# A change to a kernel

A Trainium2 kernel in raw Bass. Each change is traced through the code before it is run; then its result is given, and at the end why.

## The inputs

From the reference program:

~~~python
kernel_name = 'mk_decoder_preln_d2_seqx_r8_0beab3'
~~~

The reference program's inputs, by name, type and shape:

~~~text
x: float32 [4, 256, 256]
ctx_2048: float32 [4, 256, 256]
L0_attn_weight_qkv: float32 [384, 256]
L0_attn_weight_proj: float32 [256, 256]
L0_ffn_w1: float32 [1024, 256]
L0_ffn_w2: float32 [256, 1024]
L1_attn_W_dq: float32 [256, 64]
L1_attn_W_uq: float32 [64, 256]
L1_attn_q_ln_g: float32 [64]
L1_attn_q_ln_b: float32 [64]
L1_attn_W_dkv: float32 [256, 64]
L1_attn_W_ukv: float32 [64, 512]
L1_attn_kv_ln_g: float32 [64]
L1_attn_kv_ln_b: float32 [64]
L1_attn_W_o: float32 [256, 256]
L1_xattn_Wq: float32 [256, 256]
L1_xattn_bq: float32 [256]
L1_xattn_Wkv: float32 [256, 512]
L1_xattn_bkv: float32 [512]
L1_xattn_Wp: float32 [256, 256]
L1_xattn_bp: float32 [256]
L1_ffn_w_cls: float32 [64, 256]
L1_ffn_bias: float32 [64]
L1_ffn_w_gate_up: float32 [32, 256, 256]
L1_ffn_w_down: float32 [32, 128, 256]
~~~

## The kernel

This version passes the check below. Parts that the changes do not touch are left out, as marked.

~~~python
import concourse.bass as bass
from concourse import mybir
from contextlib import ExitStack
F32 = mybir.dt.float32
BF16 = mybir.dt.bfloat16
I16 = mybir.dt.int16
F16 = mybir.dt.float16
U32 = mybir.dt.uint32
ALU = mybir.AluOpType
ACT = mybir.ActivationFunctionType
AX = mybir.AxisListType
P = 128
NB, SEQ, D = 4, 256, 256
NT = NB * SEQ // P
KD = D // P
H, HD = 16, 16
FF = 1024
KF = FF // P
LOW = 64
NE, NROUTE, TOPK, CAP = 32, 64, 8, 128
DUMP = NB * SEQ
ROWS = DUMP + CAP
WS, EG = 16, 8
YB, LAG5 = 8, 8
LIST_AT = [0, 0, 0, 8]
WARM5 = {0: 4, 2: 2, 6: 12, 12: 2}
EARLY = 6
STEPS_B = 31
ROWLEAD = 7
COMBINE = (2, 6, 10, 14, 18, 22, 26, 29, 30, 31)
SCATTER = [e for e in range(NE) if e not in COMBINE]
ROW = D + NE
ROUND = 12582912.0
INT_AS_F16 = 2.0 ** 24
NEG = -1.0e30
LN255 = 5.541263545158426
EPS = 1e-5
PARITY_ORDER = [0, 2, 4, 6, 1, 3, 5, 7]
IN_ORDER = list(range(NT))
def decoder_kernel(nc, x_in, ctx_in, ctxT_in, wqkvT_in, wprojT_in, w1T_in, w2T_in, wdq_in, wuq_in, qg_in, qb_in,
# ... lines 41 to 43 left out
    with es:
        def sb(name, shape, dt=F32):
            return es.enter_context(nc.sbuf_tensor(name, shape, dt))
        def sem(name):
            return es.enter_context(nc.semaphore(name))
        x_rows = nc.dram_tensor("x_rows", [ROWS, ROW], F32, kind="Internal").ap()
        sums = [nc.dram_tensor(f"sums{i}", [ROWS, D], F32, kind="Internal").ap() for i in range(2)]
        ps = es.enter_context(nc.psum_tensor("ps", [P, 8, 512], F32))
        X = sb("X", [P, NT, D])
        XN = sb("XN", [P, NT, D])
        XT = sb("XT", [P, KD, NT * P])
        AT = sb("AT", [P, NT, D])
# ... lines 56 to 94 left out
        A = sb("A", [P, 16384])
# ... lines 96 to 108 left out
        CN = A[:, 15360:16384].rearrange("p (t c) -> p t c", t=NT)
        CNT = XN[:, 0:4, :].rearrange("p t c -> p (t c)")
# ... lines 111 to 115 left out
        WG = A[:, 0:512 * WS].rearrange("p (s k c) -> p s k c", s=WS, k=KD)
        WD = A[:, 8192:8192 + 256 * WS].rearrange("p (s c) -> p s c", s=WS)
        XE = A[:, 12288:12288 + 8 * ROW].rearrange("p (s c) -> p s c", s=8)
        XET = A[:, 14592:15104].rearrange("p (s k c) -> p s k c", s=2, k=KD)
        SG = AT[:, 0, :].rearrange("p (s c) -> p s c", s=2)
        HE = AT[:, 1, :].rearrange("p (s c) -> p s c", s=2)
        YE = XN
        SUM = A[:, 0:2 * NT * D].rearrange("p (a t c) -> p a t c", a=2, t=NT)
        big16 = big[:, :].bitcast(F16)
        token6 = big16[:, 0:DUMP]
        HOT = big[:, 512:1536].bitcast(BF16).rearrange("p (i t) -> p i t", i=2)
        YP = big[:, 1536:2304].bitcast(BF16).rearrange("p (i a c) -> p i a c", i=2, a=3)
        REST = big[:, 2304:2304 + D]
        slotf = big[:, 2560:2560 + NE]
        SC = sb("SC", [P, 8, 4, H])
# ... lines 131 to 143 left out
        QX = sb("QX", [P, NT, D], BF16)
        QXT = A[:, 4096:4352].bitcast(BF16).rearrange("p (s k c) -> p s k c", s=2, k=KD)
# ... lines 146 to 149 left out
        QH = A[:, 2048:3072].bitcast(BF16).rearrange("p (s c) -> p s c", s=2)
        QHT = A[:, 3072:4096].bitcast(BF16).rearrange("p (s k c) -> p s k c", s=2, k=KF)
# ... lines 152 to 155 left out
        KV = sb("KV", [P, NT, 2 * D])
# ... lines 157 to 166 left out
        VABS = XT[:, :, :].rearrange("p k c -> p (k c)").rearrange("p (t c) -> p t c", t=NT)
        svb = AT[:, 4:6, :].rearrange("p t (a c) -> p (t a) c", a=2)
        svrow = AT[:, 6:8, :].rearrange("p t (a c) -> p (t a) c", a=2)
        VI = sb("VI", [P, NT, D], F16)
# ... lines 171 to 174 left out
        QT5_words = ctx_sb[:, :, :].rearrange("p t c -> p (t c)").bitcast(U32).rearrange("p (s j e c) -> p s j e c", s=2, j=H // 2, e=2)
# ... lines 176 to 178 left out
        QR5_words = kv_flat[:, 0:1024].bitcast(U32).rearrange("p (s j c) -> p s j c", s=2, j=H // 2)
        QR5 = kv_flat[:, 0:1024].bitcast(BF16).rearrange("p (s j c) -> p s j c", s=2, j=H // 2)
        nm5 = sb("nm5", [P, 4])
# ... lines 182 to 222 left out
        S = {n: sem(n) for n in names}
# ... lines 224 to 228 left out
        LATER = 16 * (H * NT // YB)
        ye_added = [sem(f"ye_added{i}") for i in range(2)]
        block = es.enter_context(nc.Block())
        def kv_bank(t):
            return 4 + t % 2
        def row(ap):
            return ap.partition_broadcast(P)
        G4 = NB * 4
        SETS4 = (4, 6, 2)
        SUB_READY, P_READY = 10, 13
        W_SCRATCH = [A[:, 8192 + 2048 * i:10240 + 2048 * i] for i in range(2)]
        SLOTS4 = [("o", u) for u in range(5)] + [("wo", 1)] + [("o", u) for u in range(5, 8)] + [("xT", 1)] + [("o", 8), ("o", 9), ("q5", 1)] + [("o", u) for u in range(10, G4)]
        def bank4(kind, u):
            return SLOTS4.index((kind, u)) % 2
        def m4_cols(b):
            return b // 2 * SEQ
        def wait_bank4(eng, kind, u):
            i = SLOTS4.index((kind, u))
            if i >= 2:
                before, w = SLOTS4[i - 2]
                eng.wait_ge(S[{"o": "oq4_ready", "wo": "xo_ready", "xT": "x4T_ready", "q5": "uq5_ready"}[before]], w + 1)
        U5 = H * NT
        LAST5 = (U5 - 2, U5 - 1)
        LN_ORDER = [("q", 0), ("q", 1)]
        for q in range(NT + 1):
            LN_ORDER += [("q", q + 2)] * (q + 2 < NT) + [("r", q - 1)] * (q >= 1)
        def ln(kind, t):
            return LN_ORDER.index((kind, t)) + 1
        def at_unit(n, h):
            q, rest = (n - LAG5) // H, (n - LAG5) % H
            return q if n >= LAG5 and rest == h else None
        STEP_ORDER = [("v", t) for t in range(NT)] + [("k", t) for t in range(NT)]
        for s in range(NT + 2):
            STEP_ORDER += [(kind, s - i) for i, kind in enumerate(("scale", "rest", "last")) if 0 <= s - i < NT]
        ROUND_ORDER = []
        for s in range(NT + 1):
            ROUND_ORDER += [("v_up", s)] * (s < NT) + [("v_int", s - 1)] * (s >= 1)
        for s in range(NT + 3):
            ROUND_ORDER += [(kind, s - i) for kind, i in (("k_up", 0), ("part0", 1), ("k_int", 0), ("part1", 2), ("part2", 3)) if 0 <= s - i < NT]
        def stepped(kind, t):
            return STEP_ORDER.index((kind, t)) + 1
        def rounded(kind, t):
            return ROUND_ORDER.index((kind, t)) + 1
        AT_H, WO_H, WP_H, X4_H, Q5_H, X5_H, LG_H = 2, 4, 6, 8, 10, 12, 14
        ROWS_H, SUMS_H = 13, 15
        SIDE5 = []
        for q in range(NT + 1):
            done, ahead = q >= 1, q + 2 < NT
            SIDE5 += [("at", q - 1)] * done + [("wo", q + 2)] * ahead + [("wp", q - 1)] * done + [("x4", q + 2)] * ahead
            SIDE5 += [("q5", q + 2)] * ahead + [("x5", q - 1)] * done + [("lg", q - 1)] * done
        SIDE_READ = {"at": "at5T_ready", "wp": "xp_ready", "wo": "xo_ready", "x5": "x5T_ready", "x4": "x4T_ready", "lg": "lg_ready", "q5": "uq5_ready"}
        def wait_side_read(eng, i):
            if 0 <= i < len(SIDE5):
                kind, t = SIDE5[i]
                eng.wait_ge(S[SIDE_READ[kind]], t + 1)
        PBIAS = list(range(LAG5, U5))
        def wait_bias(eng, n):
            if n in PBIAS:
                eng.wait_ge(S["pbias5_ready"], PBIAS.index(n) + 1)
            else:
                eng.wait_ge(S["bias5_ready"], n + 1 - sum(m <= n for m in PBIAS))
        def ye_count(e):
            return e + 1 + sum(c <= e for c in COMBINE)
        def wait_scattered(eng, e):
            j = SCATTER.index(e)
            eng.wait_ge(ye_added[j % 2], 16 * (j // 2 + 1))
        def load_sum(eng, i, c):
            done = sums_loaded[c] if i == (len(SCATTER) - 1) % 2 else wg_loaded[c]
            eng.dma_start(SUM[:, i, 2 * c:2 * c + 2, :], sums[i][c * 2 * P:(c + 1) * 2 * P, :].rearrange("(t p) d -> p t d", p=P)).then_inc(done, 16)
        def wait_pos(eng, semaphore, count):
            if not isinstance(count, int) or count > 0:
                eng.wait_ge(semaphore, count)
        def qkv_heads(t, lo, n):
            return qkv[:, t, :].rearrange("p (g c) -> p g c", g=4)[:, :, lo:lo + n]
        def score_products(eng, e, j, done, queries=range(4), keys=None):
            for iq in queries:
                eng.wait_ge(S["qkv_ready"], 2 * iq + j + 1)
                for ik in keys or range(iq + 1):
                    q = qkv_heads(2 * iq + j, 0, 64).rearrange("p g (r d) -> p g r d", d=HD)
                    k = qkv_heads(2 * ik + j, 64, HD).unsqueeze(2).to_broadcast([P, 4, 4, HD])
                    o = prod[j][:, iq * (iq + 1) // 2 + ik, :].rearrange("p (g r d) -> p g r d", g=4, d=HD)
                    e.tensor_tensor(o, q, k, ALU.mult).then_inc(done, 1)
        def value_products(eng, e, j, done):
            for iq in range(4):
                for ik in range(iq + 1):
                    at = AT[:, j, :] if iq == 0 else prod[j][:, iq * (iq + 1) // 2 + ik, :]
                    w = SC[:, j * 4 + iq, ik, :].rearrange("p (g r) -> p g r", g=4).unsqueeze(3).to_broadcast([P, 4, 4, HD])
                    vv = qkv_heads(2 * ik + j, 80, HD).unsqueeze(2).to_broadcast([P, 4, 4, HD])
                    o = at.rearrange("p (g r d) -> p g r d", g=4, d=HD)
                    e.tensor_tensor(o, vv, w, ALU.mult).then_inc(done, 1)
        @block.sync
        def _(sp):
# ... lines 321 to 352 left out
            sp.dma_start(x_rows[DUMP:ROWS, :], zeros[:, 0:ROW]).then_inc(S["rows_ready"], 16)
            def load_weights(e):
                sp.dma_start(WG[:, e % WS, :, :], wgu_in[e, :, :].rearrange("(k p) c -> p k c", p=P)).then_inc(wg_loaded[e % 4], 16)
                sp.dma_start(WD[:, e % WS, :], wdown_in[e, :, :]).then_inc(wg_loaded[e % 4], 16)
            sp.wait_ge(S["out3_psum"], NT)
            sp.wait_ge(S["pads_ready"], 6)
            for t in range(NT):
                sp.wait_ge(S["quant_round"], rounded("part2", t))
                sp.dma_start_transpose(KT5[:, :, t * P:(t + 1) * P], kpart_rows[:, t, :]).then_inc(S["k5T_loaded"], 16)
            def query_T(t):
                sp.wait_ge(S["q5i_ready"], t + 1)
                if t >= 2:
                    sp.wait_ge(S["q5pad_ready"], 2 * (t - 1))
                sp.dma_start_transpose(QR5[:, t % 2, :, :], kpart_rows[:, t, :]).then_inc(S["q5T_loaded"], 16)
            def store_rows(t):
                sp.wait_ge(S["xn_ready"], 4 * NT + ln("r", t))
                sp.dma_start(x_rows[t * P:(t + 1) * P, 0:D], XN[:, t, :]).then_inc(S["rows_ready"], 16)
                sp.dma_start(sums[0][t * P:(t + 1) * P, :], X[:, t, :]).then_inc(x_stored, 16)
            query_T(0)
            query_T(1)
            for n in range(U5):
                sp.wait_ge(S["exp5_ready"], n + 1)
                if n not in LAST5:
                    if n >= YB:
                        sp.wait_ge(S["p5V_done"], n - YB + 1)
                    sp.dma_start_transpose(PT5[:, n % YB, :, :], Y5[:, n % YB, :]).then_inc(p5T_loaded[n % YB], 16)
                q = at_unit(n, 14)
                if q is not None and q + 2 < NT:
                    query_T(q + 2)
            sp.wait_ge(S["p5V_done"], U5)
            for e in range(4):
                load_weights(e)
            store_rows(NT - 2)
            for e in range(4, 12):
                sp.wait_ge(wg_loaded[e % 4], LATER + 32 * (e // 4))
                load_weights(e)
            store_rows(NT - 1)
            sp.wait_ge(S["router_ready"], 3)
            sp.dma_start(x_rows[0:DUMP, D:ROW].rearrange("(t p) e -> p t e", p=P), L6[:, :, 0:NE]).then_inc(S["rows_ready"], 16)
# ... lines 392 to 406 left out
        def _(pool):
# ... lines 408 to 432 left out
            def norm_rstd(n, lo=0, hi=2):
                for s in range(lo, hi):
                    tiles = slice(s, NT, 2) if n == 1 else slice(4 * s, 4 * s + 4)
                    pool.wait_ge(S["aggr_ready"], n * NT + 4 * (s + 1))
                    g.tensor_scalar(veps[:, tiles], mv[:, tiles, 1], EPS, None, ALU.add).then_inc(S["rstd_e"], 1)
                    pool.wait_ge(S["rstd_e"], 2 * n + s + 1)
                    g.tensor_tensor(rstd[:, tiles], veps[:, tiles], neghalf[:, 0:4], ALU.pow).then_inc(S["rstd_ready"], 1)
            norm_rstd(0)
            g.tensor_copy(identh[:, :], identb[:, :]).then_inc(S["pads_ready"], 1)
# ... lines 442 to 465 left out
            for w, (stage, dst) in enumerate(((w1stage, w1t), (w2stage, w2t))):
                pool.wait_ge(S["wq_step"], w + 3)
                g.tensor_scalar(dst[:, :, :], stage, 1.0, -1.0, ALU.min, ALU.max).then_inc(S["w_ternary"], 1)
            norm_rstd(2)
            norm_rstd(3)
            for s in range(NT):
                pool.wait_ge(S["laggr_ready"], 2 * (s + 1))
                g.tensor_scalar(ve4[:, 2 * s:2 * s + 2], mv4[:, 2 * s:2 * s + 2, 1], EPS, None, ALU.add).then_inc(S["rstd_e"], 1)
                pool.wait_ge(S["rstd_e"], 8 + s + 1)
                g.tensor_tensor(rs4[:, 2 * s:2 * s + 2], ve4[:, 2 * s:2 * s + 2], neghalf[:, 0:2], ALU.pow).then_inc(S["rstd_ready"], 1)
            pool.wait_ge(S["vrow_ready"], 1)
            rv = svrow[:, 2:4, :].rearrange("p k c -> p (k c)")
# ... lines 478 to 496 left out
            def ln_rstd(kind, lo, hi):
                first = ln(kind, lo)
                pool.wait_ge(S["aggr_ready"], 4 * NT + first + hi - lo - 1)
                g.tensor_scalar(veps[:, lo:hi], mv[:, lo:hi, 1], EPS, None, ALU.add).then_inc(S["rstd_e"], hi - lo)
                done = 8 + NT + 2 * (first + hi - lo - 1)
                if first < len(LN_ORDER):
                    g.tensor_scalar(nmean[:, lo:hi], mv[:, lo:hi, 0], -1.0, 0.0, ALU.mult, ALU.add).then_inc(S["rstd_e"], hi - lo)
                    pool.wait_ge(S["rstd_e"], done)
                else:
                    pool.wait_ge(S["rstd_e"], done - 1)
                g.tensor_tensor(rstd[:, lo:hi], veps[:, lo:hi], neghalf[:, 0:hi - lo], ALU.pow).then_inc(S["rstd_ready"], hi - lo)
            def ln_apply(kind, t):
                pool.wait_ge(S["rstd_ready"], 8 + NT + ln(kind, t))
                g.tensor_scalar(XN[:, t, :], X[:, t, :], nmean[:, t:t + 1], rstd[:, t:t + 1], ALU.add, ALU.mult).then_inc(S["xn_ready"], 1)
            def add_bp(t):
                pool.wait_ge(S["xn_ready"], 4 * NT + ln("q", t))
                g.tensor_tensor(X[:, t, :], X[:, t, :], bpr[:, :], ALU.add).then_inc(S["xbias_ready"], 1)
            for n in range(2 * G4):
# ... lines 515 to 522 left out
            pool.wait_ge(S["w_loaded"], 16 * 14)
            pool.wait_ge(S["uq5_ready"], 2)
            pool.wait_ge(S["mask4_ready"], 2 * G4)
            for i, lo in enumerate((64, 96)):
                g.tensor_tensor(bqr[lo:P, :], bqr[lo:P, :], bq_hi[lo:P, :], ALU.subtract).then_inc(S["front_step"], 1)
                pool.wait_ge(S["front_step"], 7 + i)
            def score_bias(n):
                h, q = n % H, n // H
                pool.wait_ge(S["max5_ready"], n + 1)
                if n >= 4:
                    pool.wait_ge(S["exp5_ready"], n - 3)
                g.tensor_scalar(b5[:, n % 4:n % 4 + 1], nm5[:, n % 4:n % 4 + 1], sq5[:, q, h:h + 1], LN255, ALU.mult, ALU.add).then_inc(S["pbias5_ready"], 1)
            def pad_queries(t, e, n):
                pool.wait_ge(S["pbias5_ready"], PBIAS.index(n) + 1)
                pool.wait_ge(S["q5T_loaded"], 16 * (t + 1))
                pool.wait_ge(S["s5_psum"], H * (t - 1))
                g.tensor_copy(QT5_words[64 * e:64 * e + 64, t % 2, :, e, :], QR5_words[64 * e:64 * e + 64, t % 2, :, :]).then_inc(S["q5pad_ready"], 1)
                pool.wait_ge(S["q5pad_ready"], 2 * t + e + 1)
            scaled5 = ktmp[:, 0, :].rearrange("p (h d) -> p h d", d=HD)
            def scale_queries(t):
                pool.wait_ge(S["q5_step"], 5 + 3 * (t - 1))
                g.tensor_scalar(sq5[:, t, :], sq5[:, t, :], 0.25, None, ALU.mult).then_inc(S["quant_step"], 1)
                heads = AT[:, t, :].rearrange("p (h d) -> p h d", d=HD)
                g.tensor_tensor(scaled5, heads, rq5[:, t, :].unsqueeze(2).to_broadcast([P, H, HD]), ALU.mult).then_inc(S["quant_step"], 1)
            def round_queries(t):
                pool.wait_ge(S["quant_step"], 5 * NT + 4 * (t - 2) + 2)
                g.tensor_scalar(scaled5, scaled5, 1.0, ROUND, ALU.mult, ALU.add).then_inc(S["quant_step"], 1)
            def write_queries(t):
                pool.wait_ge(S["quant_step"], 5 * NT + 4 * (t - 2) + 3)
                g.tensor_scalar(kpart[:, t, :, 0, :], scaled5, 1.0, -ROUND, ALU.mult, ALU.add).then_inc(S["quant_step"], 1)
                pool.wait_ge(S["quant_step"], 5 * NT + 4 * (t - 2) + 4)
                g.tensor_copy(kpart_words[:, t, :, 1:3, :], kpart_words[:, t, :, 0:1, :].to_broadcast([P, H, 2, HD // 2])).then_inc(S["q5i_ready"], 1)
            for n in range(LAG5, U5 + LAG5 + H):
                q, at = (n - LAG5) // H, (n - LAG5) % H
                ahead = q + 2 < NT
                if n in PBIAS:
                    score_bias(n)
                if n == U5 + LAG5:
                    pool.wait_ge(S["p5V_done"], U5)
                    g.iota(token6, pattern=[[1, DUMP]], base=0, channel_multiplier=0, allow_small_or_imprecise_dtypes=True).then_inc(S["const6_ready"], 1)
                if at == WO_H + 1 and ahead:
                    ln_rstd("q", q + 2, q + 3)
                if at == WO_H + 2 and ahead:
                    ln_apply("q", q + 2)
                if at in (AT_H + 1, AT_H + 2) and 1 <= q < NT - 1:
                    pad_queries(q + 1, at - AT_H - 1, n)
                if at == WP_H + 1 and q >= 1:
                    ln_rstd("r", q - 1, q)
                if at == WP_H + 2 and 1 <= q < NT:
                    ln_apply("r", q - 1)
                if at == Q5_H and ahead:
                    add_bp(q + 2)
                if at == Q5_H + 1 and ahead:
                    scale_queries(q + 2)
                if at == Q5_H + 2 and ahead:
                    round_queries(q + 2)
                if at == Q5_H + 3 and ahead:
                    write_queries(q + 2)
            def gather(e):
                if e % EG == 0:
                    pool.wait_ge(S["list_ready"], 2 * (e // EG) + 1)
                if e >= 8:
                    pool.wait_ge(S["ye_ready"], ye_count(e - 8))
                g.indirect_dma_start(out=XE[:, e % 8, :], out_offset=None, in_=x_rows,
                                     in_offset=bass.IndirectOffsetOnAxis(ap=slot_token[:, e:e + 1], axis=0),
                                     bounds_check=ROWS - 1, oob_is_err=True).then_inc(xe_loaded[e % 8], 16)
            def scatter(e):
                j = SCATTER.index(e)
                pool.wait_ge(S["ye_ready"], ye_count(e))
                if j == 0:
                    pool.wait_ge(x_stored, 16 * NT)
                if j >= 2:
                    wait_scattered(pool, SCATTER[j - 2])
                g.indirect_dma_start(out=sums[j % 2], out_offset=bass.IndirectOffsetOnAxis(ap=slot_token[:, e:e + 1], axis=0),
                                     in_=YE[:, e % 8, :], in_offset=None, bounds_check=ROWS - 1,
                                     oob_is_err=True, compute_op=ALU.add).then_inc(ye_added[j % 2], 16)
# ... lines 599 to 607 left out
        def _(act):
            a = nc.scalar
            def copy_T(m, s, t):
                act.wait_ge(S["tp_psum"], m * NT + s + 1)
                a.activation(XT[:, :, t * P:(t + 1) * P], ps[:, s % 2, 0:D].rearrange("p (k c) -> p k c", k=KD), ACT.Copy).then_inc(S["tp_ready"], 1)
# ... lines 613 to 618 left out
            def copy_kv(t):
                act.wait_ge(S["kv_psum"], t + 1)
                a.activation(KV[:, t, :], ps[:, kv_bank(t), :], ACT.Copy).then_inc(S["kv_copied"], 1)
            w_flat = [w1stage.rearrange("p k c -> p (k c)"), w2stage.rearrange("p k c -> p (k c)")]
            def weight_size(w):
                act.wait_ge(S[("w1_loaded", "w2_loaded")[w]], 16)
                a.activation(W_SCRATCH[w], w_flat[w], ACT.Abs, accum_out=wsum[:, w:w + 1]).then_inc(S["wabs_ready"], 1)
            weight_size(0)
            copy_kv(0)
# ... lines 628 to 641 left out
            for i in range(NB):
# ... lines 643 to 645 left out
                for e in range(2):
                    a.activation(E2[:, i % 2, e, :], ps[:, 2 + i % 2, e * D:(e + 1) * D], ACT.Exp, scale=1.0 / 16, bias=b2[:, i % 2, e:e + 1],
                                 accum_out=sum2[:, i % 2, e:e + 1]).then_inc(S["exp2_ready"], 1)
            a.activation(VABS[:, :, :], KV[:, :, D:2 * D], ACT.Abs).then_inc(S["vabs_ready"], 1)
            a.activation(table[:, 0:1], neghalf[:, 0:1], ACT.Gelu_apprx_tanh)
            def first_copy(t):
                act.wait_ge(S["qxT_psum"], t + 1)
                a.activation(QXT[:, t % 2, :, :], ps[:, t % 2, 0:P].bitcast(BF16).rearrange("p (k c) -> p k c", k=KD), ACT.Copy).then_inc(S["qxT_ready"], 1)
# ... lines 654 to 672 left out
            def values4_out(t):
                act.wait_ge(S["v4_psum"], t + 1)
                a.activation(V4[:, t, :, 0:HD], ps[:, t % 2, 0:D].rearrange("p (h c) -> p h c", h=H), ACT.Copy).then_inc(S["v4_ready"], 1)
# ... lines 676 to 691 left out
            def round_up(t, rows, source):
                act.wait_ge(S["quant_step"], stepped(source, t))
                a.activation(rows, rows, ACT.Identity, bias=roundc[:, 0:1]).then_inc(S["quant_round"], 1)
            def round_down(kind, t, dst, rows):
                act.wait_ge(S["quant_round"], rounded(kind, t))
                a.activation(dst, rows, ACT.Identity, bias=roundc[:, 1:2]).then_inc(S["quant_round"], 1)
            def cast_part(i, t):
                act.wait_ge(S["quant_step"], stepped(("scale", "rest", "last")[i], t))
                a.activation(kpart[:, t, :, i, :], KV[:, t, 0:D].rearrange("p (h d) -> p h d", h=H), ACT.Copy).then_inc(S["quant_round"], 1)
# ... lines 701 to 715 left out
            def route_exp(lo, hi, count):
                act.wait_ge(S["step6"], count)
                a.activation(L6[:, lo:hi, :], L6[:, lo:hi, :], ACT.Exp).then_inc(S["exp6_ready"], 1)
            def side_copy(slot, bank, lo, done):
                a.activation(XTs[:, slot, :, :], ps[:, bank, lo:lo + D].rearrange("p (k c) -> p k c", k=KD), ACT.Copy).then_inc(S[done], 1)
# ... lines 721 to 730 left out
            for n in range(U5 + LAG5 + H):
# ... lines 732 to 739 left out
                if at_unit(n, AT_H) is not None and q >= 1:
                    act.wait_ge(S["at5T_psum"], q + (len(LAST5) if q == NT else 0))
                    if q >= 2:
                        act.wait_ge(S["lg_psum"], q - 1)
# ... lines 744 to 760 left out
                if n < U5:
# ... lines 762 to 767 left out
                    a.activation(Y5[:, n % YB, :], ps[:, 2 * ((n + 1) % 3):2 * ((n + 1) % 3) + 2, :], ACT.Exp, scale=sq5[:, q, h:h + 1],
                                 bias=b5[:, n % 4:n % 4 + 1], accum_out=sum5[:, n:n + 1]).then_inc(S["exp5_ready"], 1)
                    t = (n - LAG5) // H - 1
                    if t >= 0 and at_unit(n, ROWS_H) is not None:
                        act.wait_ge(S["xn_ready"], 4 * NT + ln("r", t))
                        act.dma_start(x_rows[t * P:(t + 1) * P, 0:D], XN[:, t, :]).then_inc(S["rows_ready"], 16)
                    if t >= 0 and at_unit(n, SUMS_H) is not None:
# ... lines 775 to 807 left out
        def _(pe):
            T = nc.tensor
            pe.wait_ge(S["const_ready"], 9)
            def keep_warm(bank, count):
                for _ in range(count):
                    T.matmul(ps[:, bank, :], identb[:, :], identb[:, :].unsqueeze(1).to_broadcast([P, 4, P]), start=True, stop=True)
            def to_T(m, s, src, ready, count):
                c = m * NT + s + 1
                pe.wait_ge(ready, count)
                if c > 2:
                    pe.wait_ge(S["tp_ready"], c - 2)
                for k in range(KD):
                    last = T.transpose(ps[:, s % 2, k * P:(k + 1) * P], src[:, k * P:(k + 1) * P], identf[:, :])
                last.then_inc(S["tp_psum"], 1)
            def project(m, s, t, bank, w, n, done, free, free_count):
                pe.wait_ge(S["tp_ready"], m * NT + s + 1)
                if free is not None and free_count > 0:
                    pe.wait_ge(free, free_count)
                for k in range(KD):
                    last = T.matmul(ps[:, bank, 0:n], XT[:, k, t * P:(t + 1) * P], w[:, k, 0:n], start=(k == 0), stop=(k == KD - 1))
                last.then_inc(done, 1)
# ... lines 829 to 839 left out
            def project_kv(t):
                if t >= 2:
                    pe.wait_ge(S["kv_copied"], t - 1)
                for k in range(KD):
                    T.matmul(ps[:, kv_bank(t), :], ctxT[:, k, t * P:(t + 1) * P], wkv5[:, k, :], start=(k == 0), stop=False)
                T.matmul(ps[:, kv_bank(t), :], first3[:, :], bkv_hi, start=False, stop=True).then_inc(S["kv_psum"], 1)
# ... lines 846 to 881 left out
            def first_T(t):
                pe.wait_ge(S["qx_ready"], t + 1)
                if t >= 2:
                    pe.wait_ge(S["qxT_ready"], t - 1)
                for k in range(KD):
                    last = T.transpose(ps[:, t % 2, k * 64:(k + 1) * 64].bitcast(BF16), QX[:, t, k * P:(k + 1) * P], identb[:, :])
                last.then_inc(S["qxT_psum"], 1)
# ... lines 889 to 941 left out
            def values4(t):
                if t >= 2:
                    pe.wait_ge(S["v4_ready"], t - 1)
                T.matmul(ps[:, t % 2, 0:D], CNT[LOW:P, t * P:(t + 1) * P], wuv[LOW:P, :], start=True, stop=True).then_inc(S["v4_psum"], 1)
# ... lines 946 to 967 left out
            def heads4(buf, g, b, lo, hi):
                return [buf[32 * r:32 * r + 32, g, b * SEQ + lo:b * SEQ + hi] for r in range(4)]
# ... lines 970 to 987 left out
            for b in range(NB):
                pe.wait_ge(S["max4_ready"], 2 * (G4 - 1) if b < NB - 1 else 2 * G4)
                for t in range(2):
                    last = T.transpose(ps[:, b % 2, m4_cols(b) + t * P:m4_cols(b) + (t + 1) * P], MM4[:, 2 * b + t, :], identf[:, :])
# ... lines 992 to 994 left out
            def out_proj(t, bank, lo, j):
                last = T.matmul(ps[:, bank, lo:lo + D], QT4[:, j, t * P:(t + 1) * P], woT2[:, j, :], start=(j == 0), stop=(j == 1))
                if j == 1:
                    last.then_inc(S["wo_psum"], 1)
            def side_T(source, bank, lo, done):
                for k in range(KD):
                    last = T.transpose(ps[:, bank, lo + k * P:lo + (k + 1) * P], source[:, k * P:(k + 1) * P], identf[:, :])
                last.then_inc(S[done], 1)
            def side_part(slot, w, cols, bank, lo, k, done, start=True):
                last = T.matmul(ps[:, bank, lo:lo + cols], XTs[:, slot, k, :], w[:, k, 0:cols], start=(k == 0 and start), stop=(k == KD - 1))
                if k == KD - 1:
                    last.then_inc(S[done], 1)
            pe.wait_ge(S["w_loaded"], 16 * 14)
            for i in range(G4 + 2):
# ... lines 1009 to 1022 left out
                if i >= 2:
# ... lines 1024 to 1042 left out
                    if u == 7:
                        wait_bank4(pe, "xT", 1)
                        for t in range(2):
                            pe.wait_ge(S["xn_ready"], 4 * NT + ln("q", t))
                            side_T(XN[:, t, :], bank4("xT", 1), t * D, "x4T_psum")
                    if u == 9:
# ... lines 1049 to 1053 left out
            def early_positions():
                pe.wait_ge(S["router_ready"], 1)
                T.matmul(ps[:, 3, 0:EARLY * NE], lower[:, :], mr6[:, 0:EARLY, :].rearrange("p t e -> p (t e)"), start=True, stop=False)
                for t in range(EARLY - 1):
                    later = EARLY - 1 - t
                    T.matmul(ps[:, 3, (t + 1) * NE:EARLY * NE], onesb[:, :], mr6[:, t:t + 1, :].to_broadcast([P, later, NE]), start=False, stop=(t == EARLY - 2))
                for t in range(EARLY):
                    last = T.matmul(ps[:, 3, EARLY * NE:NT * NE], onesb[:, :], mr6[:, t:t + 1, :].to_broadcast([P, NT - EARLY, NE]), start=(t == 0), stop=False)
                last.then_inc(S["pos6_psum"], 1)
            pe.wait_ge(S["k5T_loaded"], 16 * NT)
            pe.wait_ge(S["quant_round"], rounded("v_int", NT - 1))
            def codes_T(n):
                pe.wait_ge(S["exp5_ready"], n + 1)
                codes = Y5[:, n % YB, :].bitcast(F16)
                for k in range(8):
                    last = T.matmul(ps[:, 2 * (n - LAST5[0]) + k // 4, k % 4 * P:(k % 4 + 1) * P], codes[:, k * P:(k + 1) * P], identh[:, :], start=True, stop=True)
                last.then_inc(S["at5T_psum"], 1)
            side = 0
            for n in range(U5 + LAG5 + H):
                before = side
                if n < U5:
                    h, q = n % H, n // H
                    if h == 0:
                        pe.wait_ge(S["q5pad_ready"], 2 * max(q + 1, 2))
                    if n == 2:
                        pe.wait_ge(S["oq4_ready"], G4)
                        pe.wait_ge(S["uq5_ready"], 2)
                    if n >= 3:
                        pe.wait_ge(S["exp5_ready"], n - 2)
                    for c in range(2):
                        done = T.matmul(ps[:, 2 * ((n + 1) % 3) + c, :], QT5[:, q % 2, h // 2, h % 2, :], KT5[:, h // 2, c * 512:(c + 1) * 512], start=True, stop=True)
                    done.then_inc(S["s5_psum"], 1)
                if LAG5 <= n < U5 + LAG5:
                    m = n - LAG5
                    h, q = m % H, m // H
                    pe.wait_ge(p5T_loaded[m % YB], 16 * (m // YB + 1))
# ... lines 1090 to 1119 left out
                if at_unit(n, X4_H) is not None and q + 2 < NT:
                    wait_side_read(pe, side - 1)
                    pe.wait_ge(S["xn_ready"], 4 * NT + ln("q", q + 2))
                    side_T(XN[:, q + 2, :], bank, 0, "x4T_psum")
                    side += 1
# ... lines 1125 to 1132 left out
                if at_unit(n, X5_H) is not None and q >= 1:
                    wait_side_read(pe, side - 1)
                    pe.wait_ge(S["xn_ready"], 4 * NT + ln("r", q - 1))
                    side_T(XN[:, q - 1, :], bank, D, "x5T_psum")
                    side += 1
# ... lines 1138 to 1157 left out
            def list_grid(n):
                pe.wait_ge(S["onehot_ready"], 2 * n + 4)
                if n >= 1:
                    pe.wait_ge(S["list_ready"], 2 * n)
                for t in range(NT):
                    last = T.matmul(ps[:, 3, 256 + n * 64:320 + n * 64], HI6[:, n, t, :, :].rearrange("p e c -> p (e c)"), VL6[:, n, t, :, :].rearrange("p e c -> p (e c)"), start=(t == 0), stop=(t == NT - 1))
                last.then_inc(S["grid_psum"], 1)
            def list_spread(n):
                pe.wait_ge(S["diag_ready"], n + 1)
                T.matmul(ps[:, 3, n * 64:(n + 1) * 64], spread6[:, :], diag6[:, n % 2, :, :].rearrange("p e c -> p (e c)"), start=True, stop=True).then_inc(S["list_psum"], 1)
# ... lines 1168 to 1174 left out
            def combine(i, c):
                if c == 0:
                    pe.wait_ge(S["part_step"], 4 * (i + 1))
                for t in range(2 * c, 2 * c + 2):
                    for a in range(3):
                        done = T.matmul(ps[:, 4 + c, (t % 2) * D:(t % 2 + 1) * D], HOT[:, i % 2, t * P:(t + 1) * P], YP[:, i % 2, a, :],
                                        start=(i == 0 and a == 0 and t % 2 == 0), stop=(i == len(COMBINE) - 1 and a == 2), skip_group_check=True)
                done.then_inc(S["comb_psum"], 1)
            late = [(i, c) for i, e in enumerate(COMBINE) for c in range(4) if e + 4 + c >= NE]
            LATE = [[(i, c) for i, c in late if COMBINE[i] < NE - 4], [(i, c) for i, c in late if COMBINE[i] == NE - 3],
# ... lines 1185 to 1223 left out
        def _(dve):
            v = nc.vector
            def norm_stats(n, s, count):
                order = PARITY_ORDER if n == 1 else IN_ORDER
                if s < NT:
                    if n == 0:
                        dve.wait_ge(S["x_loaded" if s < 4 else "x2_loaded"], 16)
                    else:
                        dve.wait_ge(S["x_ready"], count + s + 1)
                    v.bn_stats(stats[:, order[s], :], X[:, order[s], :]).then_inc(S["stats_ready"], 1)
                if s >= 1:
                    dve.wait_ge(S["stats_ready"], n * NT + s)
                    v.bn_aggr(mv[:, order[s - 1], :], stats[:, order[s - 1], :]).then_inc(S["aggr_ready"], 1)
            def norm(n, lo=0, hi=NT):
                order = PARITY_ORDER if n == 1 else IN_ORDER
                for s in range(lo, hi):
                    t = order[s]
                    dve.wait_ge(S["rstd_ready"], 2 * n + s // 4 + 1)
                    v.tensor_scalar(XN[:, t, :], X[:, t, :], mv[:, t, 0:1], rstd[:, t:t + 1], ALU.subtract, ALU.mult).then_inc(S["xn_ready"], 1)
            def residual(s, t, bank, done, count):
                dve.wait_ge(done, count)
                v.tensor_tensor(X[:, t, :], X[:, t, :], ps[:, bank, 0:D], ALU.add).then_inc(S["x_ready"], 1)
# ... lines 1246 to 1258 left out
            dve.wait_ge(S["const_ready"], 17)
            v.tensor_reduce(third[:, :], identf[:, 64:P].rearrange("p (a b) -> p b a", a=2)[:, 0:1, :], AX.X, ALU.add).then_inc(S["front_step"], 1)
            dve.wait_ge(S["bkv_loaded"], 16)
            for lo in (64, 96):
                v.tensor_tensor(bkvr[lo:P, :], bkvr[lo:P, :], bkv_hi[lo:P, :], ALU.subtract).then_inc(S["front_step"], 1)
                dve.wait_ge(S["front_step"], 2 if lo == 64 else 3)
            v.tensor_tensor(first3[:, :], third[:, :].to_broadcast([P, P]), identf[:, 0:1].to_broadcast([P, P]), ALU.add).then_inc(S["front_step"], 1)
            norm(0, 4, NT)
            def score_sums(j, iq):
                off = iq * (iq + 1) // 2
                dve.wait_ge(S[f"prod{j}_ready"], off + iq + 1)
                v.tensor_reduce(SC[:, j * 4 + iq, 0:iq + 1, :], prod[j][:, off:off + iq + 1, :].rearrange("p s (h d) -> p (s h) d", d=HD),
                                AX.X, ALU.add).then_inc(S["step1"], 1)
            for iq in range(4):
                score_products(dve, v, 0, S["prod0_ready"], range(iq, iq + 1))
# ... lines 1274 to 1276 left out
            dve.wait_ge(S["step1"], 8)
            v.tensor_reduce(mx1[:, :, :], SC[:, :, :, :].rearrange("p a k h -> p a h k"), AX.X, ALU.max).then_inc(S["step1"], 1)
            dve.wait_ge(S["step1"], 9)
            v.tensor_tensor(SC[:, :, :, :], SC[:, :, :, :], mx1[:, :, :].unsqueeze(2).to_broadcast([P, 8, 4, H]), ALU.subtract).then_inc(S["step1"], 1)
            dve.wait_ge(S["exp1_ready"], 1)
            v.tensor_reduce(rs1[:, :, :], SC[:, :, :, :].rearrange("p a k h -> p a h k"), AX.X, ALU.add).then_inc(S["step1"], 1)
            dve.wait_ge(S["stat_psum"], 1)
            v.tensor_scalar(wmean[:, :], ps[:, 6, 0:2], 1.0 / (FF * D), EPS, ALU.mult, ALU.max).then_inc(S["front_step"], 1)
# ... lines 1285 to 1379 left out
            for s in range(NT + 1):
# ... lines 1381 to 1387 left out
                if s == 1:
                    dve.wait_ge(S["stat_psum"], 2)
                    v.tensor_reduce(vm2[:, :], ps[:, 6, 0:D].rearrange("p (k c) -> p k c", k=KD), AX.X, ALU.max).then_inc(S["vscale_ready"], 1)
                    dve.wait_ge(S["vscale_ready"], 1)
                    v.tensor_scalar(svrv[:, 0, :], vm2[:, :], 1.0 / 127, 1e-8, ALU.mult, ALU.max).then_inc(S["vscale_ready"], 1)
                    dve.wait_ge(S["vscale_ready"], 2)
                    v.reciprocal(svrv[:, 1, :], svrv[:, 0, :]).then_inc(S["vscale_ready"], 1)
# ... lines 1395 to 1397 left out
                if s >= 1:
                    dve.wait_ge(S["rstd_ready"], 8 + s)
                    for k in range(2):
                        c = 2 * (s - 1) + k
                        v.tensor_scalar(CN[:, s - 1, k * LOW:(k + 1) * LOW], ps[:, 2 + (s - 1) % 4, k * LOW:(k + 1) * LOW], mv4[:, c, 0:1], rs4[:, c:c + 1],
                                        ALU.subtract, ALU.mult).then_inc(S["cn_ready"], 1)
            v.tensor_reduce(kone[:, :], identf[:, :].rearrange("p (r c) -> p c r", r=4)[:, HD:HD + 4, :], AX.X, ALU.add).then_inc(S["const6_ready"], 1)
            dve.wait_ge(S["kv_copied"], NT)
            v.tensor_reduce(kmax[:, :, :], KV[:, :, 0:D].rearrange("p t (h d) -> p t h d", h=H), AX.X, ALU.max, apply_absolute_value=True).then_inc(S["kscale_ready"], 1)
            dve.wait_ge(S["const6_ready"], 5)
            for j in range(8):
                dve.wait_ge(S["upk_psum"], j + 1)
                v.tensor_scalar(KT4[:, j % 4, (j // 4) * 512:(j // 4 + 1) * 512], ps[:, 3 + 2 * (j % 3), :], kone[:, j % 4:j % 4 + 1], None, ALU.add).then_inc(S["upk_ready"], 1)
            dve.wait_ge(S["kscale_ready"], 1)
            v.tensor_scalar(sk[:, :, :], kmax[:, :, :], 1.0 / 127, 1e-8, ALU.mult, ALU.max).then_inc(S["kscale_ready"], 1)
            dve.wait_ge(S["kscale_ready"], 2)
            v.reciprocal(rk[:, :, :], sk[:, :, :]).then_inc(S["kscale_ready"], 1)
            dve.wait_ge(S["pads_ready"], 9)
            for i in range(G4):
# ... lines 1417 to 1419 left out
                for t, (lo, hi) in enumerate(((P + SEQ, 2 * SEQ), (P, P + SEQ))):
                    v.tensor_reduce(MM4[:, 2 * b + t, :].rearrange("p (r c) -> p r c", r=4)[:, :, HD + g], sc[:, :, lo:hi], AX.X, ALU.max, negate=True).then_inc(S["max4_ready"], 1)
            for b in range(NB):
                dve.wait_ge(S["m4T_psum"], min(b + 3, NB))
                q = QT4[:, :, b * SEQ:(b + 1) * SEQ]
                v.tensor_tensor(q, q, ps[:, b % 2, m4_cols(b):m4_cols(b) + SEQ].unsqueeze(1).to_broadcast([P, 4, SEQ]), ALU.add).then_inc(S["qm4_ready"], 1)
            def side_residual(t, bank, lo, psum, done):
                dve.wait_ge(S[psum], t + 1)
                v.tensor_tensor(X[:, t, :], X[:, t, :], ps[:, bank, lo:lo + D], ALU.add).then_inc(S[done], 1)
            def side_stats(kind, t, done, count):
                dve.wait_ge(S[done], count)
                v.bn_stats(stats[:, t, :], X[:, t, :]).then_inc(S["stats_ready"], 1)
                dve.wait_ge(S["stats_ready"], 4 * NT + ln(kind, t))
                v.bn_aggr(mv[:, t, :], stats[:, t, :]).then_inc(S["aggr_ready"], 1)
            def side_norm(kind, t):
                dve.wait_ge(S["rstd_ready"], 8 + NT + ln(kind, t))
                v.tensor_scalar(XN[:, t, :], X[:, t, :], mv[:, t, 0:1], rstd[:, t:t + 1], ALU.subtract, ALU.mult).then_inc(S["xn_ready"], 1)
            def queries_in(t, bank, lo):
                dve.wait_ge(S["q5_psum"], t + 1)
                v.tensor_tensor(AT[:, t, :], ps[:, bank, lo:lo + D], bqr[:, :], ALU.add).then_inc(S["uq5_ready"], 1)
            def query_scales(lo, hi, first):
                dve.wait_ge(S["uq5_ready"], hi)
                heads = AT[:, lo:hi, :].rearrange("p t (h d) -> p (t h) d", d=HD)
                s5 = sq5[:, lo:hi, :].rearrange("p t h -> p (t h)")
                r5q = rq5[:, lo:hi, :].rearrange("p t h -> p (t h)")
                v.tensor_reduce(s5, heads, AX.X, ALU.max, apply_absolute_value=True).then_inc(S["q5_step"], 1)
                dve.wait_ge(S["q5_step"], first + 1)
                v.tensor_scalar(s5, s5, 1.0 / 127, 4e-8, ALU.mult, ALU.max).then_inc(S["q5_step"], 1)
                dve.wait_ge(S["q5_step"], first + 2)
                v.reciprocal(r5q, s5).then_inc(S["q5_step"], 1)
            for u in range(G4):
# ... lines 1451 to 1466 left out
                if u == 13:
                    dve.wait_ge(S["pads_ready"], 10)
                    for t in range(2):
                        dve.wait_ge(S["q5T_loaded"], 16 * 2)
                        for e in range(2):
                            v.tensor_copy(QT5[64 * e:64 * e + 64, t, :, e, :], QR5[64 * e:64 * e + 64, t, :, :]).then_inc(S["q5pad_ready"], 1)
                if u == 4:
                    for t in range(2):
# ... lines 1475 to 1496 left out
            def step(inst, last=True):
                inst.then_inc(S["step6"], 1)
                c6[0] += 1
                if last:
                    dve.wait_ge(S["step6"], c6[0])
            def per_tile(a, lo, hi, n):
                return a[:, lo:hi].unsqueeze(2).to_broadcast([P, hi - lo, n])
            def route_scores(lo, hi, k):
                lg, x6 = LG5[:, lo:hi, :], L6[:, lo:hi, :]
                step(v.tensor_reduce(s6[:, 0, lo:hi], lg, AX.X, ALU.max))
                step(v.tensor_tensor(x6, lg, per_tile(s6[:, 0, :], lo, hi, NROUTE), ALU.subtract))
                assert c6[0] == (2, STEPS_B)[k - 1]
                dve.wait_ge(S["exp6_ready"], k)
                step(v.tensor_reduce(s6[:, 1, lo:hi], x6, AX.X, ALU.add))
                step(v.reciprocal(s6[:, 1, lo:hi], s6[:, 1, lo:hi]))
                step(v.tensor_tensor(x6, x6, per_tile(s6[:, 1, :], lo, hi, NROUTE), ALU.mult))
                step(v.tensor_tensor(BI6[:, lo:hi, :], x6, rbias[:, :].unsqueeze(1).to_broadcast([P, hi - lo, NROUTE]), ALU.add))
            def route_top(lo, hi):
                for t in range(lo, hi):
                    step(v.max(top6[:, t, :], BI6[:, t, :]), t == hi - 1)
                for t in range(lo, hi):
                    step(v.match_replace(RP6[:, t, :], top6[:, t, :], BI6[:, t, :], NEG), t == hi - 1)
            def route_chosen(lo, hi):
                step(v.tensor_tensor(mr6[:, lo:hi, :], BI6[:, lo:hi, 0:NE], RP6[:, lo:hi, 0:NE], ALU.not_equal))
                dve.sem_inc(S["router_ready"], 1)
            def route_masked(lo, hi):
                x6 = L6[:, lo:hi, :]
                step(v.tensor_tensor(MK6[:, lo:hi, :], BI6[:, lo:hi, :], RP6[:, lo:hi, :], ALU.not_equal))
                step(v.tensor_tensor(x6, x6, MK6[:, lo:hi, :], ALU.mult))
                step(v.tensor_reduce(s6[:, 2, lo:hi], x6, AX.X, ALU.add), False)
                step(v.tensor_reduce(s6[:, 3, lo:hi], L6[:, lo:hi, NE:NROUTE], AX.X, ALU.add), False)
                step(v.tensor_scalar(pos6[:, lo:hi, :], mr6[:, lo:hi, :], -4096.0, 4096.0, ALU.mult, ALU.add))
            def route_weights(lo, hi):
                total, zero, scale = s6[:, 2, lo:hi], s6[:, 3, lo:hi], s6[:, 4, lo:hi]
                step(v.tensor_scalar(total, total, 1e-20, None, ALU.add))
                step(v.reciprocal(total, total))
                step(v.tensor_scalar(total, total, 1.5, None, ALU.mult))
                step(v.tensor_tensor(zero, total, zero, ALU.mult))
                step(v.scalar_tensor_tensor(scale, zero, 1.0, total, ALU.add, ALU.mult))
                v.tensor_tensor(L6[:, lo:hi, 0:NE], L6[:, lo:hi, 0:NE], per_tile(s6[:, 4, :], lo, hi, NE), ALU.mult).then_inc(S["router_ready"], 1)
            def route_digits(lo, hi, k):
                dve.wait_ge(S["pos6_psum"], k)
                pos = ps[:, 3, lo * NE:hi * NE].rearrange("p (t e) -> p t e", e=NE)
                p6, w6, h6 = pos6[:, lo:hi, :], wr6[:, lo:hi, :], hi6[:, lo:hi, :]
                step(v.tensor_tensor(p6, p6, pos, ALU.add))
                step(v.tensor_scalar(w6, p6, 0.125, -0.4375, ALU.mult, ALU.add))
                step(v.tensor_scalar(h6, w6, ROUND, -ROUND, ALU.add, ALU.add))
                step(v.scalar_tensor_tensor(lo6[:, lo:hi, :], h6, -8.0, p6, ALU.mult, ALU.add), False)
                step(v.tensor_tensor(val6[:, lo:hi, :], per_tile(tok6[:, :], lo, hi, NE), p6, ALU.subtract))
            def onehots(n, part=None, lo=0, hi=NT):
                experts = slice(EG * n, EG * n + EG)
                spread = lambda a, c: a[:, lo:hi, experts].unsqueeze(3).to_broadcast([P, hi - lo, EG, c])
                digits = lambda c: iota6[:, 0:c].unsqueeze(1).unsqueeze(1).to_broadcast([P, hi - lo, EG, c])
                if part in (None, 0):
                    v.tensor_tensor(LO6[:, n, lo:hi, :, :], digits(8), spread(lo6, 8), ALU.is_equal).then_inc(S["list_step"], 1)
                if part in (None, 1):
                    v.tensor_tensor(HI6[:, n, lo:hi, :, :], digits(16), spread(hi6, 16), ALU.is_equal).then_inc(S["onehot_ready"], 1)
                if part in (None, 2):
                    dve.wait_ge(S["list_step"], 1 if hi == EARLY else 3 * n + 2)
                    v.tensor_tensor(VL6[:, n, lo:hi, :, :], LO6[:, n, lo:hi, :, :], spread(val6, 8), ALU.mult).then_inc(S["onehot_ready"], 1)
            def list_diagonal(n):
                dve.wait_ge(S["grid_psum"], n + 1)
                grid = ps[:, 3, 256 + n * 64:320 + n * 64].rearrange("p (e c) -> p e c", e=EG)
                v.tensor_tensor(diag6[:, n % 2, :, :], grid, same6[:, :].unsqueeze(2).to_broadcast([P, EG, 8]), ALU.mult).then_inc(S["diag_ready"], 1)
            def tokens(n):
                dve.wait_ge(S["list_psum"], n + 1)
                found = ps[:, 3, n * 64:(n + 1) * 64].rearrange("p (e c) -> p e c", e=EG)
                v.tensor_tensor(pick6[:, n % 2, :, :], found, low6[:, :].unsqueeze(1).to_broadcast([P, EG, 8]), ALU.mult).then_inc(S["list_step"], 1)
                dve.wait_ge(S["list_step"], 3 * n + 3)
                v.tensor_reduce(list6[:, n % 2, :], pick6[:, n % 2, :, :], AX.X, ALU.add).then_inc(S["list_step"], 1)
                dve.wait_ge(S["list_step"], 3 * n + 4)
                v.tensor_scalar(slot_token[:, EG * n:EG * n + EG], list6[:, n % 2, :], slot6[:, 0:1], None, ALU.add).then_inc(S["list_ready"], 1)
                v.tensor_scalar(slotf[:, EG * n:EG * n + EG], list6[:, n % 2, :], slot6[:, 0:1], None, ALU.add).then_inc(S["list_ready"], 1)
            for n in range(U5 + LAG5 + H):
                if n < U5:
                    h, q = n % H, n // H
                    dve.wait_ge(S["s5_psum"], n + 1)
                    if n - 4 in PBIAS:
                        wait_bias(dve, n - 4)
                    v.tensor_reduce(nm5[:, n % 4:n % 4 + 1], ps[:, 2 * ((n + 1) % 3):2 * ((n + 1) % 3) + 2, :].rearrange("p a c -> p (a c)"), AX.X, ALU.max, negate=True).then_inc(S["max5_ready"], 1)
                    if n not in PBIAS:
                        dve.wait_ge(S["max5_ready"], n + 1)
                        if n >= 4:
                            dve.wait_ge(S["exp5_ready"], n - 3)
                        v.tensor_scalar(b5[:, n % 4:n % 4 + 1], nm5[:, n % 4:n % 4 + 1], sq5[:, q, h:h + 1], LN255, ALU.mult, ALU.add).then_inc(S["bias5_ready"], 1)
                q = (n - LAG5) // H
                bank = 6 + (q + 1) % 2
                if n == U5:
                    dve.wait_ge(S["lg_ready"], EARLY)
                    route_scores(0, EARLY, 1)
                if at_unit(n, 0) is not None and q >= 1:
                    dve.wait_ge(S["p5V_done"], q * H)
# ... lines 1589 to 1667 left out
_ARGS = [("x", None), ("ctx_2048", None), ("ctx_2048", (2, 0, 1)), ("L0_attn_weight_qkv", (1, 0)), ("L0_attn_weight_proj", (1, 0)),
# ... lines 1669 to 1673 left out
def kernel(**inputs):
# ... lines 1675 to 1679 left out
    for i, (name, order) in enumerate(_ARGS):
# ... lines 1681 to 1687 left out
        args.append(nc.dram_tensor(f"in_{i}", a.shape, mybir.dt.from_np(a.dtype), kind="ExternalInput").ap())
    out = nc.dram_tensor("out_0", (NB, SEQ, D), F32, kind="ExternalOutput").ap()
# ... lines 1690 to 1693 left out
~~~

## The check

Each version is built for the chip and then run in the instruction-level simulator with its race detector on. The run must end, and the outputs must be finite and agree with the reference within bounds. A version can fail by a data race, a semaphore race, a deadlock, NaN or inf, wrong values, a read of memory that it has not written, or a refusal by the build. The simulator fills memory that was never written with NaN and refuses most reads of bytes that still belong to an earlier tile. The race detector takes semaphore waits and drains, with what follows from them, as order. Queue order serves between TensorE's matmuls and transposes, except in the row-tile case below; on another engine it does not order a compute instruction's write after an earlier compute instruction's read, whatever the distance. It also counts as data races, when nothing orders them, two engines on one PSUM bank and 32-partition quadrant, reads included; two matmuls from different row tiles of one tiling mode into one bank and quadrant; and two Pool instructions in which different Q7 cores both read or both write the same 16 partitions, the cores being counted from each operand's start partition. A wait on an engine's compute instruction covers its earlier compute instructions. Most reads of SBUF or PSUM bytes last written under another tensor's name are refused, padding included.

## Change 1, to the kernel above

~~~diff
--- before.py
+++ after.py
@@ -1573,7 +1573,7 @@
                     dve.wait_ge(S["s5_psum"], n + 1)
                     if n - 4 in PBIAS:
                         wait_bias(dve, n - 4)
-                    v.tensor_reduce(nm5[:, n % 4:n % 4 + 1], ps[:, 2 * ((n + 1) % 3):2 * ((n + 1) % 3) + 2, :].rearrange("p a c -> p (a c)"), AX.X, ALU.max, negate=True).then_inc(S["max5_ready"], 1)
+                    v.tensor_scalar(A[:, 13312:13824].bitcast(BF16), ps[:, 2 * ((n + 1) % 3):2 * ((n + 1) % 3) + 2, :].rearrange("p a c -> p (a c)"), -1.0, 3.0e38, ALU.mult, ALU.min, accum_out=nm5[:, n % 4:n % 4 + 1]).then_inc(S["max5_ready"], 1)
                     if n not in PBIAS:
                         dve.wait_ge(S["max5_ready"], n + 1)
                         if n >= 4:
~~~

### Trace

1. The diff has one hunk, in the DVE unit loop.
   - `v.tensor_reduce(nm5..., ALU.max, negate=True)` becomes `v.tensor_scalar(A[:, 13312:13824].bitcast(BF16), ps[...], -1.0, 3.0e38, ALU.mult, ALU.min, accum_out=nm5[:, n % 4:n % 4 + 1])`.
   - The PSUM source (two banks), the nm5 column and `max5_ready` +1 stay.
   - New: a 1024-element BF16 main output in 512 fp32 words of A, the same place for every n.

2. Shapes and legality. The source is 2 × 512 = 1024 fp32 per partition. The destination is 512 words seen as 1024 bf16. The counts agree, and byte offset 13312·4 is aligned. There is one PSUM tensor input and an SBUF output; the 4-byte write rule concerns PSUM outputs only. The accumulator target nm5 is fp32. No illegal operand appears.

3. Does the accumulator give −max? Each element is −x. If the accumulator folds with op1, min over −x equals −max(x), the old value. The Trainium skill does not say which op folds. Choosing MIN with a neutral 3e38 fits that reading; a sum would give wrong values. This stays a smaller doubt. −x in bf16 stays finite at score magnitudes, and no printed line reads the scratch as data.

4. Who else owns A words 13312..13823? XE spans 12288..14591 (8 × 288 words), so the scratch covers part of XE. WG is 0..8191, WD 8192..12287, XET starts at 14592, CN at 15360, and W_SCRATCH ends at 12287. Gathers into XE wait for `list_ready`, which DVE's `tokens` increments; those increments need routing of the final tiles, which depends on the last units. DVE's wide writes therefore precede them. The A views of lines 96 to 108 and 111 to 115 are left out, so a further stage-5 occupant cannot be excluded, nor asserted.

5. PSUM. The banks `2*((n+1)%3)` and the next are read after `s5_psum` n+1, as before, and PE rewrites them at n+3 after `exp5_ready` n+1. Exp n needs bias n, which needs max n. Whether ACT reads the same banks only after the bias is in left-out lines 762 to 767, which are untouched. No new PSUM access arises.

6. nm5 reuse. The accumulator writes column n%4. For n ≥ 12, `wait_bias(dve, n - 4)` covers Pool's read of the previous value. The consumers `score_bias` (Pool) and the DVE bias wait for `max5_ready` n+1, carried by the replaced instruction. The count stays one per unit, so no wait is starved.

7. Are successive writes of the scratch ordered? Every trip writes the same 512 words; before the change the only output was a column rotating over four.
   - n=0 to 7: `if n not in PBIAS` holds, and DVE waits for `max5_ready` n+1 itself. Write n is complete before write n+1. These are closed.
   - n=8: the wait at n=7 reached 8, so this write is ordered after all earlier ones.
   - n=9: n=8 is in PBIAS (LAG5 = 8), so DVE takes no wait on `max5_ready` 9. Before its write at n=9 it waits for `s5_psum` 10. n−4 = 5 is not in PBIAS, so no bias wait applies.

8. Does `s5_psum` 10 carry completion of max 8? PE issues unit 9 after `exp5_ready` 7, i.e. exp of unit 6. That chain covers max 6, not max 8 or max 7. The `at5`-type side waits at q=0 are left out from line 1589, but the printed one there needs `q >= 1`; at n=9, q = 0. So the printed lines hold no edge from write 8 to write 9.

9. A middle trip, n=60: `wait_bias(dve, 56)` reaches `pbias5_ready` 49, covering max 56. `s5_psum` 61 follows exp 57, covering max 57. Writes 58 and 59 to the same bytes are not covered. Some trips hold side work with waits, but most heads cannot have such work for every n.

10. Does the DVE queue close this? The stated order is semaphore waits and drains, with queue order serving between TensorE instructions. The skill's VectorE page says the per-op DRAIN is a start-to-start gap, not a visibility fence, and that it does not make a same-engine read-after-write safe. That measurement concerns read-after-write; write-after-write is not named, so a detector that lets DVE writes follow in order would pass this.

11. Forecast: the shared scratch overwritten at n=9 without a wait on the write of n=8 is the first likely fault, a data race on A. Behind it rank the accumulator's fold op (wrong values) and an unseen owner of the A words. If same-engine writes count as ordered, the change passes, with the scratch as its riskiest access.

Verdict before the run: it fails with a data race (chance of passing: 42 in 100).

### Result

The version failed with a data race.

~~~text
RaceCondition: Single-core race (core 0)
WRITE(A) without proper synchronization with prior op WRITE(A) which is DVE instruction #450, but this WRITE is only synchronized with DVE instructions through #448.
Prior Instruction I-7852 : DVE TensorScalarPtr wait:S[s5_psum]>=9 out=[dt.bfloat16@A_set+26624:[[32768, 128], [1, 1024]], dt.float32@nm5_set:[[4, 128], [1, 1]]] in=[dt.float32@ps_set:[[4096, 128], [1, 1024]], -1, 300000000000000000000000000000000000000] op0=AluOpType.mult reverse0=False op1=AluOpType.min reverse1=False apply_transpose=False is_tensor_scalar_addr=False is_scalar_tensor_tensor=False is_tensor_tensor_scan=False negate_second_output=False  update:S[max5_ready]++1
Current Instruction I-7854 : DVE TensorScalarPtr wait:S[s5_psum]>=10 out=[dt.bfloat16@A_set+26624:[[32768, 128], [1, 1024]], dt.float32@nm5_set+1:[[4, 128], [1, 1]]] in=[dt.float32@ps_set+1024:[[4096, 128], [1, 1024]], -1, 300000000000000000000000000000000000000] op0=AluOpType.mult reverse0=False op1=AluOpType.min reverse1=False apply_transpose=False is_tensor_scalar_addr=False is_scalar_tensor_tensor=False is_tensor_tensor_scan=False negate_second_output=False  update:S[max5_ready]++1
Prior Instruction Traceback:
  File
~~~

## Trying a fix

Steps 7 and 8 found it: I-7852 (`s5_psum` 9, unit 8) and I-7854 (`s5_psum` 10, unit 9) write the same `A` scratch, with DVE order reaching only #448, not #450. Each write needs a wait for the preceding unit's `max5_ready`; the traceback is cut.

~~~diff
--- before.py
+++ after.py
@@ -1574,4 +1574,5 @@
                     if n - 4 in PBIAS:
                         wait_bias(dve, n - 4)
+                    wait_pos(dve, S["max5_ready"], n)
                     v.tensor_scalar(A[:, 13312:13824].bitcast(BF16), ps[:, 2 * ((n + 1) % 3):2 * ((n + 1) % 3) + 2, :].rearrange("p a c -> p (a c)"), -1.0, 3.0e38, ALU.mult, ALU.min, accum_out=nm5[:, n % 4:n % 4 + 1]).then_inc(S["max5_ready"], 1)
                     if n not in PBIAS:
~~~

At unit n, count n of `max5_ready` means units 0 to n-1 have finished, so every scratch write follows the last. `wait_pos` skips count zero; the awaited increments all precede the wait in DVE's own program, so no deadlock or changed count arises. Two doubts remain: whether the accumulator folds with `ALU.min`, and whether a left-out view owns words 13312 to 13823 of `A` during these units. Passing is more likely than either fault. Chance of passing: 80 in 100.

The patched version passed the check.

The passing run confirms that ordering consecutive scratch writes removes the race. The outputs agree with the reference and nothing else is reported on those words of `A`; the patched version was not run on a chip. The patch cures the fault and keeps the whole change. It gives up starting a unit's maximum before the preceding one has finished. At n = 1 to 8 the added wait repeats order that DVE already has.

## Why change 1 failed

The deciding rule is the check's: outside TensorE only waits and drains, with what follows from them, count as order, so two DVE writes to the same bytes need one between them. Before the change, `v.tensor_reduce(nm5...)` had no scratch output. Its only output rotated over four columns, so neighbouring units never overlapped.

On a chip, likely only the checker objects. No printed line reads the scratch as data, and the gathers into XE, which overlaps it, come after the loop's lists. The skill's stale results are for read-after-write. Not run.

The trace in hindsight. The forecast was right. Steps 7 and 8 decided it, and their missing edge is the one that the patch supplies.

The first result settles step 10's doubt: the detector does not take DVE queue order for write-after-write. Step 3's fold op was a guess; the patched version's agreement with the reference bears out the min reading in the simulator. Step 4's possible other owner of the A words rested on left-out views; the patched version met no conflict there, though those views stay unseen. Step 9's open writes at n = 60 also rest on left-out lines of the DVE loop; the report stops at unit 9 and does not test them.

To carry over. When a reduction becomes an op with a discarded main output, check that output's bytes across consecutive trips: under this check, one fixed scratch written by DVE, or by any engine but TensorE, needs each write ordered after the previous one by a wait or a drain, or by what follows from one, even if nothing reads it.
